# A change to a kernel

A Trainium2 kernel in Tile for eight cores. Each change is traced through the code before it is run; then its result is given, and at the end why.

## The inputs

From the reference program:

~~~python
kernel_name = 'mk_seq_preln_d1_jaxref_r4_c3c013'
~~~

The reference program's inputs, by name, type and shape, before any split over the cores:

~~~text
L0_attn_x: bfloat16 [4, 2048, 512]
L0_attn_time_maa_k: bfloat16 [1, 1, 512]
L0_attn_time_maa_v: bfloat16 [1, 1, 512]
L0_attn_time_maa_r: bfloat16 [1, 1, 512]
L0_attn_time_maa_g: bfloat16 [1, 1, 512]
L0_attn_time_decay: bfloat16 [32, 1]
L0_attn_time_faaaa: bfloat16 [32, 1]
L0_attn_Wr: bfloat16 [512, 512]
L0_attn_Wk: bfloat16 [512, 512]
L0_attn_Wv: bfloat16 [512, 512]
L0_attn_Wg: bfloat16 [512, 512]
L0_attn_Wo: bfloat16 [512, 512]
L0_attn_gamma: bfloat16 [512]
L0_attn_beta: bfloat16 [512]
L0_ffn_W0: bfloat16 [2048, 512]
L0_ffn_bias0: bfloat16 [2048]
L0_ffn_W1: bfloat16 [512, 2048]
L0_ffn_bias1: bfloat16 [512]
~~~

## The kernel

This version passes the check below.

~~~python
from concourse import mybir, bass
BF = mybir.dt.bfloat16
F32 = mybir.dt.float32
I32 = mybir.dt.int32
ALU = mybir.AluOpType
ACT = mybir.ActivationFunctionType
AX = mybir.AxisListType
P = 128
C = 512
NB = 4
NT = 8
H = 32
NF = 16
EPS_LN = 1e-5
EPS_GN = 1e-5 * 144
def input_shard_spec():
    return {}
def kernel(tc, ins, outs):
    nc = tc.nc
    ins = {k: v[tuple(slice(None) for _ in v.shape)] for k, v in ins.items()}
    outs = [o[tuple(slice(None) for _ in o.shape)] for o in outs]
    out = outs[0]
    V, S, G, PE = nc.vector, nc.scalar, nc.gpsimd, nc.tensor
    from contextlib import ExitStack
    with ExitStack() as es:
        sb = es.enter_context(tc.sbuf_pool(name="sb", bufs=1))
        wk = es.enter_context(tc.sbuf_pool(name="wk", bufs=2))
        ps = es.enter_context(tc.psum_pool(name="ps", bufs=1))
        dr = es.enter_context(tc.tile_pool(name="dr", bufs=1, space=bass.MemoryType.DRAM))
        es.enter_context(tc.manual_schedule(engines={mybir.EngineType.Pool}))
        es_early = ExitStack()
        ea = es_early.enter_context(tc.sbuf_pool(name="ea", bufs=1))
        tpb = ps.tile([P, 512], F32, name="tpb")
        half = [0]
        def pmm(name, tag="mm", dt=F32):
            if tag == "tp":
                half[0] ^= 1
                t = tpb[:, 256 * half[0]:256 * half[0] + 256]
                return t if dt == F32 else t.bitcast(dt)
            n = 512 * (1 if dt == F32 else 2)
            return ps.tile([P, n], dt, name=name, tag=tag, bufs={"mm": 3, "sc": 2, "y": 2}[tag])
        def x4(name):
            return ea.tile([P, NB, 512], BF, name=name, tag="x4", bufs=4)
        pid_s = nc.sync.partition_id()
        xf = ins["L0_attn_x"].flatten_outer_dims()
        x = sb.tile([P, NT, C], BF, name="x")
        xh = ea.tile([1, C], BF, name="xh")
        for q in range(4):
            src = xf[bass.ds(pid_s * 1024 + q * 256, 256), :].rearrange("(t p) c -> p t c", p=P)
            nc.sync.dma_start(x[:, 2 * q:2 * q + 2, :], src)
            if q == 0:
                nc.sync.dma_start(xh[:], xf[bass.ds((pid_s * 1024 + 8191) % 8192, 1), :])
        def wT_load(pool, name, nb_out, nb_in):
            t = pool.tile([P, nb_in, nb_out * P], BF, name="wT_" + name)
            nc.sync.dma_start_transpose(t[:], ins[name])
            return t
        td = ins["L0_attn_time_decay"].flatten()
        tdm = ea.tile([8, NB], BF, name="tdm")
        nc.gpsimd.dma_start(tdm[:], td.rearrange("(b h) -> h b", h=8))
        tdu = ea.tile([P, 2, H], BF, name="tdu")
        nc.gpsimd.dma_start(tdu[:, 0, :], td.partition_broadcast(P))
        nc.gpsimd.dma_start(tdu[:, 1, :], ins["L0_attn_time_faaaa"].flatten().partition_broadcast(P))
        vr = ea.tile([16, P], BF, name="vr")
        vr2 = ea.tile([24, P], BF, name="vr2")
        for i, n in enumerate(["time_maa_k", "time_maa_v", "time_maa_r", "time_maa_g"]):
            nc.scalar.dma_start(vr[4 * i:4 * i + 4, :], ins["L0_attn_" + n].flatten().rearrange("(b p) -> b p", p=P))
        wv_nat = x4("wv_nat")
        nc.scalar.dma_start(wv_nat[:], ins["L0_attn_Wv"].rearrange("(o p) c -> p o c", p=P))
        wkT = wT_load(ea, "L0_attn_Wk", 4, 4)
        wrT = wT_load(ea, "L0_attn_Wr", 4, 4)
        wgT = wT_load(ea, "L0_attn_Wg", 4, 4)
        woT = wT_load(sb, "L0_attn_Wo", 4, 4)
        w0T = wT_load(sb, "L0_ffn_W0", NF, 4)
        w1T = wT_load(sb, "L0_ffn_W1", 4, NF)
        first = ExitStack()
        first.enter_context(tc.manual_schedule(engines={mybir.EngineType.PE, mybir.EngineType.Activation, mybir.EngineType.DVE}))
        warm = sb.tile([P, 256], BF, name="warm")
        V.memset(warm[:], 0.5)
        ident = sb.tile([P, P], BF, name="ident")
        V.memset(ident[:], 1.0)
        blk = sb.tile([P, 8, 16], BF, name="blk")
        V.memset(blk[:], 1.0)
        sel = ea.tile([8, P], BF, name="sel")
        V.memset(sel[:], 1.0)
        It = ea.tile([P, 64], BF, name="It")
        V.memset(It[:], 1.0)
        alt = ea.tile([P, 4, 2], F32, name="alt")
        V.memset(alt[:, :, 0:1], 0.0)
        V.memset(alt[:, :, 1:2], 1.0)
        G.affine_select(out=ident[:], in_=ident[:], pattern=[[1, P]], compare_op=ALU.is_equal, fill=0.0, base=0, channel_multiplier=-1)
        G.affine_select(out=blk[:], in_=blk[:], pattern=[[-16, 8], [0, 16]], compare_op=ALU.is_ge, fill=0.0, base=0, channel_multiplier=1)
        G.affine_select(out=blk[:], in_=blk[:], pattern=[[16, 8], [0, 16]], compare_op=ALU.is_ge, fill=0.0, base=15, channel_multiplier=-1)
        G.affine_select(out=sel[:], in_=sel[:], pattern=[[1, P]], compare_op=ALU.is_ge, fill=0.0, base=0, channel_multiplier=-16)
        G.affine_select(out=sel[:], in_=sel[:], pattern=[[-1, P]], compare_op=ALU.is_ge, fill=0.0, base=15, channel_multiplier=16)
        pid_v = nc.vector.partition_id()
        hm = sb.tile([P, 1], F32, name="hm")
        V.tensor_copy(hm[:], alt[:].rearrange("p a b -> p (a b)")[:, bass.ds(pid_v, 1)])
        hmb = ea.tile([1, 1], BF, name="hmb")
        V.tensor_copy(hmb[:], hm[0:1, :])
        cen = ea.tile([P, P], BF, name="cen")
        V.scalar_tensor_tensor(cen[:], blk[:].rearrange("p a b -> p (a b)"), -1.0 / 16, ident[:], ALU.mult, ALU.add)
        par = sb.tile([P, 2], F32, name="par")
        V.tensor_reduce(par[:], blk[:, :, 0:1].rearrange("p (g two) o -> p two (g o)", two=2), AX.X, ALU.add)
        e63 = ea.tile([P, 1], F32, name="e63")
        c64 = ea.tile([P, 17], F32, name="c64")
        ci = ea.tile([P, 64], F32, name="ci")
        Et = ea.tile([P, 64], F32, name="Et")
        for q in range(2):
            r = slice(64 * q, 64 * q + 64)
            G.iota(e63[r, :], [[0, 1]], base=63, channel_multiplier=-1, allow_small_or_imprecise_dtypes=True)
            G.iota(Et[r, :], [[1, 64]], base=-1, channel_multiplier=-1, allow_small_or_imprecise_dtypes=True)
            G.affine_select(out=It[r, :], in_=It[r, :], pattern=[[1, 64]], compare_op=ALU.is_equal, fill=0.0, base=0, channel_multiplier=-1)
        for q in range(2):
            r = slice(64 * q, 64 * q + 64)
            G.affine_select(out=Et[r, :], in_=Et[r, :], pattern=[[1, 64]], compare_op=ALU.is_gt, fill=1e34, base=0, channel_multiplier=-1)
        G.iota(c64[:], [[64, 17]], base=0, channel_multiplier=0, allow_small_or_imprecise_dtypes=True)
        G.iota(ci[:], [[1, 64]], base=0, channel_multiplier=0, allow_small_or_imprecise_dtypes=True)
        v = sb.tile([P, NT, C], BF, name="v")
        nc.gpsimd.dma_start(vr2[0:4, :], ins["L0_attn_gamma"].rearrange("(b p) -> b p", p=P))
        nc.gpsimd.dma_start(vr2[4:8, :], ins["L0_attn_beta"].rearrange("(b p) -> b p", p=P))
        nc.gpsimd.dma_start(vr2[8:24, :], ins["L0_ffn_bias0"].rearrange("(b p) -> b p", p=P))
        b1bc = sb.tile([P, C], BF, name="b1bc")
        nc.gpsimd.dma_start(b1bc[:], ins["L0_ffn_bias1"].partition_broadcast(P))
        def rsqrt_steps(o, var, n, scale, eps, tag):
            v = wk.tile([P, n], F32, name="rs_v" + tag, bufs=2)
            b = wk.tile([P, n], F32, name="rs_b" + tag, bufs=2)
            y = wk.tile([P, n], F32, name="rs_y" + tag, bufs=2)
            y2 = wk.tile([P, n], F32, name="rs_z" + tag, bufs=2)
            yield V.tensor_scalar(v[:], var, 0.5 * scale, 0.5 * eps, ALU.mult, ALU.add)
            yield V.tensor_scalar(y[:].bitcast(I32), v[:].bitcast(I32), -0.5, 1597463007.0 - 4194304.0, ALU.mult, ALU.add)
            for src, dst in ((y[:], y2[:]), (y2[:], o)):
                if n == 1:
                    yield V.tensor_scalar(b[:], src, src, v[:], ALU.mult, ALU.mult)
                    yield V.tensor_scalar(dst, b[:], 1.5, src, ALU.subtract, ALU.mult)
                else:
                    yield V.tensor_tensor(b[:], src, src, ALU.mult)
                    yield V.tensor_tensor(b[:], b[:], v[:], ALU.mult)
                    yield V.scalar_tensor_tensor(dst, b[:], 1.5, src, ALU.subtract, ALU.mult)
        def weave(steps, work):
            work = list(work)
            for _ in steps:
                if work:
                    work.pop(0)()
            for fn in work:
                fn()
        lwrow = ea.tile([P, H], F32, name="lwrow")
        lwP = ea.tile([P, NB], F32, name="lwP")
        kwt = ea.tile([P, H, 16], BF, name="kwt")
        w64 = sb.tile([P, 17, NB], F32, name="w64")
        rwt = sb.tile([P, NB, 64], BF, name="rwt")
        vec = sb.tile([P, 40], F32, name="vec")
        def w64_table():
            for b in range(NB):
                S.activation(w64[:, :, b], c64[:], ACT.Exp, scale=lwP[:, b:b + 1])
        def rw_table():
            for b in range(NB):
                S.activation(rwt[:, b, :], ci[:], ACT.Exp, scale=lwP[:, b:b + 1])
        def late_vectors():
            vt2 = pmm("vt2", "tp", BF)
            PE.transpose(vt2[:, 0:24], vr2[:], ident[0:24, 0:24])
            V.tensor_copy(vec[:, 16:40], vt2[:, 0:24])
        def maa(i, b):
            return vec[:, 4 * i + b:4 * i + b + 1]
        wvT = ea.tile([P, NB, C], BF, name="wvT")
        def wv_centre(b):
            t = pmm("wvp")
            for o in range(4):
                PE.matmul(t[:, o * P:(o + 1) * P], wv_nat[:, o, b * P:(b + 1) * P], cen[:], start=True, stop=True)
            S.copy(wvT[:, b, :], t[:])
        O = 8
        xT = ea.tile([P, NB, 1024 + O], BF, name="xT")
        dT = ea.tile([P, NB, 1024], BF, name="dT")
        mv = ea.tile([P, NT + 1, 2], F32, name="mv")
        rst = ea.tile([P, NT + 1], F32, name="rst")
        V.memset(mv[:, 0, :], 1.0)
        xnh = ea.tile([1, C], BF, name="xnh")
        kT = sb.tile([P, NB, 1024], BF, name="kT")
        Sall = ea.tile([P, 17, NB, 32], F32, name="Sall")
        V.memset(Sall[:, 0], 0.0)
        D = sb.tile([P, 4, 8, 64], BF, name="D")
        xkvs, kvs = {}, {}
        dparts = {}
        def decay_a(g):
            lwg = lwrow[:].rearrange("p (b g q) -> p g b q", b=4, g=4, q=2)[:, g]
            da = wk.tile([P, 4, 2, 64], F32, name="da", tag="f2k", bufs=2)
            Eb = Et[:].unsqueeze(1).unsqueeze(1).to_broadcast([P, 4, 2, 64])
            G.tensor_tensor(da[:], lwg.unsqueeze(3).to_broadcast([P, 4, 2, 64]), Eb, ALU.mult)
            dparts["a", g] = da
        def decay_b(g):
            S.activation(D[:, g], dparts["a", g][:].rearrange("p b q i -> p (b q) i"), ACT.Exp)
        def decay_u(g):
            ug = tdu[:, 1, :].rearrange("p (b g q) -> p g b q", b=4, g=4, q=2)[:, g]
            Ib = It[:].unsqueeze(1).unsqueeze(1).to_broadcast([P, 4, 2, 64])
            ud = ea.tile([P, 4, 2, 64], BF, name="ud", bufs=3)
            G.tensor_tensor(ud[:], ug.unsqueeze(3).to_broadcast([P, 4, 2, 64]), Ib, ALU.mult)
            dparts[g] = ud
        def decay_table(g):
            V.tensor_tensor(D[:, g], D[:, g], dparts[g][:].rearrange("p b q i -> p (b q) i"), ALU.add)
        def stats(i):
            st = wk.tile([P, 6], F32, name="st", bufs=4)
            V.bn_stats(st[:], x[:, i, :])
            V.bn_aggr(mv[:, 1 + i, :], st[:])
        def halo_stats():
            sth = ea.tile([1, 6], F32, name="sth")
            V.bn_stats(sth[:], xh[:])
            V.bn_aggr(mv[0:1, 0, :], sth[:])
        def inv_std(q0, q1):
            c0 = 2 * q0 + (1 if q0 else 0)
            c1 = 2 * q1 + 3
            return rsqrt_steps(rst[:, c0:c1], mv[:, c0:c1, 1], c1 - c0, 1.0, EPS_LN, "lhmn"[q0])
        tps = {}
        def ln_apply(i):
            xi = ea.tile([P, C], BF, name="xn", bufs=3)
            V.tensor_scalar(xi[:], x[:, i, :], mv[:, 1 + i, 0:1], rst[:, 1 + i:2 + i], ALU.subtract, ALU.mult)
            tps[i] = xi
        def ln_transpose(q):
            tps["t", q] = tp = pmm("xtp", "mm", BF)
            for j, i in enumerate((2 * q, 2 * q + 1)):
                for b in range(NB):
                    PE.transpose(tp[:, b * 256 + j * P:b * 256 + (j + 1) * P], tps[i][:, b * P:(b + 1) * P], ident[:])
        def ln_copy(q):
            S.copy(xT[:, :, O + q * 256:O + (q + 1) * 256], tps["t", q][:].rearrange("p (b t) -> p b t", b=NB))
        def shift_diff(q, E):
            lo, hi = q * 256, (q + 1) * 256
            E.tensor_tensor(dT[:, :, lo:hi], xT[:, :, O + lo - 1:O + hi - 1], xT[:, :, O + lo:O + hi], ALU.subtract)
        def mix_alloc(q):
            xkv = x4("xkv")
            xkvs[q] = xkv[:, :, 0:256], xkv[:, :, 256:512]
        def k_mix(q):
            lo, hi = q * 256, (q + 1) * 256
            xk = xkvs[q][0]
            return ([lambda b=b: V.tensor_scalar(xk[:, b, :], dT[:, b, lo:hi], maa(0, b), None, ALU.mult) for b in range(NB)]
                    + [lambda: V.tensor_tensor(xk, xk, xT[:, :, O + lo:O + hi], ALU.add)])
        def v_mix(q):
            lo, hi = q * 256, (q + 1) * 256
            for b in range(NB):
                S.activation(xkvs[q][1][:, b, :], dT[:, b, lo:hi], ACT.Copy, scale=maa(1, b))
        def v_add(q):
            lo, hi = q * 256, (q + 1) * 256
            xv = xkvs[q][1]
            G.tensor_tensor(xv, xv, xT[:, :, O + lo:O + hi], ALU.add)
        def k_proj(q, m):
            lo, hi = q * 256, (q + 1) * 256
            t = pmm("kp")
            for mm in range(2):
                for b in range(NB):
                    PE.matmul(t[:, mm * 256:mm * 256 + 256], wkT[:, b, (m + mm) * P:(m + mm + 1) * P], xkvs[q][0][:, b, :], start=(b == 0), stop=(b == NB - 1))
            S.copy(kT[:, m:m + 2, lo:hi], t[:].rearrange("p (m t) -> p m t", m=2))
        def v_proj(q, j):
            i = 2 * q + j
            t = pmm("vp", "sc")
            for b in range(NB):
                PE.matmul(t[:], xkvs[q][1][:, b, j * P:(j + 1) * P], wvT[:, b, :], start=(b == 0), stop=(b == NB - 1))
            S.copy(v[:, i, :], t[:])
        def kw_transpose(i):
            kvs["t", i] = tk = pmm("tk", "tp", BF)
            for b in range(NB):
                PE.transpose(tk[:, b * P:(b + 1) * P], kT[:, b, i * P:(i + 1) * P], ident[:])
        def kw_scale(i):
            kw = wk.tile([P, C], BF, name="kw", bufs=3)
            V.tensor_tensor(kw[:], kvs["t", i][:, 0:C], kwt[:].rearrange("p h n -> p (h n)"), ALU.mult)
            kvs[i] = kw
        def kv_outer(q):
            kvs["kv", q] = kv = [pmm("kv", "y") for _ in range(2)]
            for j in range(2):
                i = 2 * q + j
                for p in range(16):
                    b, g = p // 4, p % 4
                    for h in range(2):
                        r = slice(64 * h, 64 * h + 64)
                        PE.matmul(kv[h][32 * g:32 * g + 32, j * 128 + b * 32:j * 128 + b * 32 + 32], kvs[i][r, 32 * p:32 * p + 32],
                                  v[r, i, 32 * p:32 * p + 32], start=True, stop=True, tile_position=(64 * h, 32 * g))
        def state_steps(q):
            for j in range(2):
                for h in range(2):
                    c = 4 * q + 2 * j + h
                    yield V.tensor_tensor(Sall[:, c + 1], Sall[:, c], w64[:, 1, :].unsqueeze(2).to_broadcast([P, NB, 32]), ALU.mult)
                    yield V.tensor_tensor(Sall[:, c + 1], Sall[:, c + 1], kvs["kv", q][h][:, j * 128:(j + 1) * 128].rearrange("p (b c) -> p b c", b=4), ALU.add)
        rT = sb.tile([P, NB, 1024], BF, name="rT")
        gT = sb.tile([P, NB, 1024], BF, name="gT")
        rg = {}
        def r_mix(hf):
            lo, hi = hf * 512, (hf + 1) * 512
            rg[0, hf] = xr = x4("xr")
            add = G.tensor_tensor
            if hf == 0:
                mul = [lambda b=b: V.tensor_scalar(xr[:, b, :], dT[:, b, lo:hi], maa(2, b), None, ALU.mult) for b in range(NB)]
            else:
                mul = [lambda b=b: S.activation(xr[:, b, :], dT[:, b, lo:hi], ACT.Copy, scale=maa(2, b)) for b in range(NB)]
            return (mul
                    + [lambda: add(xr[:], xr[:], xT[:, :, O + lo:O + hi], ALU.add)])
        def g_mix(hf):
            lo, hi = hf * 512, (hf + 1) * 512
            rg[1, hf] = xg = x4("xg")
            if hf == 0:
                mul = [lambda b=b: V.tensor_scalar(xg[:, b, :], dT[:, b, lo:hi], maa(3, b), None, ALU.mult) for b in range(NB)]
            else:
                mul = [lambda b=b: S.activation(xg[:, b, :], dT[:, b, lo:hi], ACT.Copy, scale=maa(3, b)) for b in range(NB)]
            return (mul + [lambda: (G if hf else V).tensor_tensor(xg[:], xg[:], xT[:, :, O + lo:O + hi], ALU.add)])
        def run(fns):
            for fn in fns:
                fn()
        def rg_proj(k, hf, m):
            w = wgT if k else wrT
            rg["t", k, hf, m] = t = pmm("rgp")
            for b in range(NB):
                PE.matmul(t[:], w[:, b, m * P:(m + 1) * P], rg[k, hf][:, b, :], start=(b == 0), stop=(b == NB - 1))
        def rg_copy(k, hf, m):
            lo, hi = hf * 512, (hf + 1) * 512
            if k:
                S.activation(gT[:, m, lo:hi], rg["t", k, hf, m][:], ACT.Silu)
            else:
                S.copy(rT[:, m, lo:hi], rg["t", k, hf, m][:])
        wps = pmm("wps", "y")
        def warm_up(n):
            for _ in range(n):
                PE.matmul(wps[:, 0:256], warm[:, 0:P], warm[:], start=True, stop=True)
        warm_up(26)
        S.activation(lwrow[:], tdu[:, 0, :], ACT.Exp)
        lp = pmm("lp", "tp")
        PE.matmul(lp[:, 0:NB], sel[:], tdm[:], start=True, stop=True)
        S.activation(lwP[:], lp[:, 0:NB], ACT.Exp)
        stats(0)
        stats(1)
        halo_stats()
        weave(inv_std(0, 0), [lambda: V.tensor_scalar(lwrow[:], lwrow[:], 1e4, 1e-30, ALU.min, ALU.max),
                              lambda: V.tensor_scalar(lwrow[:], lwrow[:], -1.0, None, ALU.mult),
                              lambda: V.tensor_scalar(lwP[:], lwP[:], 1e4, -1.0, ALU.min, ALU.mult)])
        decay_a(0)
        decay_a(1)
        for b in range(3):
            wv_centre(b)
        S.activation(kwt[:], lwrow[:].unsqueeze(2).to_broadcast([P, H, 16]), ACT.Exp, scale=e63[:])
        ln_apply(0)
        ln_apply(1)
        V.tensor_scalar(xnh[:], xh[:], mv[0:1, 0, 0:1], rst[0:1, 0:1], ALU.subtract, ALU.mult)
        ln_transpose(0)
        hp = pmm("hp", "tp")
        for b in range(NB):
            PE.matmul(hp[:, b:b + 1], xnh[0:1, b * P:(b + 1) * P], hmb[0:1, 0:1], start=True, stop=True)
        ln_copy(0)
        wv_centre(3)
        vt = pmm("vt", "tp", BF)
        PE.transpose(vt[:, 0:16], vr[:], ident[0:16, 0:16])
        warm_up(28)
        decay_b(0)
        decay_b(1)
        decay_u(0)
        decay_u(1)
        decay_a(2)
        decay_a(3)
        stats(2)
        stats(3)
        V.tensor_copy(xT[:, :, O - 1:O], hp[:, 0:NB].unsqueeze(2))
        V.tensor_copy(vec[:, 0:16], vt[:, 0:16])
        mix_alloc(0)
        weave(inv_std(1, 1), [lambda: shift_diff(0, V)] + k_mix(0))
        v_mix(0)
        v_add(0)
        decay_u(2)
        ln_apply(2)
        ln_apply(3)
        k_proj(0, 0)
        ln_transpose(1)
        ln_copy(1)
        k_proj(0, 2)
        stats(4)
        stats(5)
        mix_alloc(1)
        weave(inv_std(2, 2), [lambda: shift_diff(1, V)] + k_mix(1))
        v_mix(1)
        v_add(1)
        v_proj(0, 0)
        v_proj(0, 1)
        ln_apply(4)
        ln_apply(5)
        stats(6)
        stats(7)
        kw_transpose(0)
        kw_transpose(1)
        kw_scale(0)
        kw_scale(1)
        w64_table()
        k_proj(1, 0)
        ln_transpose(2)
        ln_copy(2)
        k_proj(1, 2)
        mix_alloc(2)
        weave(inv_std(3, 3), [lambda: shift_diff(2, V)] + k_mix(2))
        v_mix(2)
        v_add(2)
        v_proj(1, 0)
        v_proj(1, 1)
        kw_transpose(2)
        kw_transpose(3)
        kv_outer(0)
        weave(state_steps(0), [lambda: ln_apply(6), lambda: ln_apply(7), lambda: kw_scale(2), lambda: kw_scale(3), lambda: decay_table(0)])
        decay_u(3)
        k_proj(2, 0)
        ln_transpose(3)
        ln_copy(3)
        k_proj(2, 2)
        mix_alloc(3)
        run([lambda: shift_diff(3, V)] + k_mix(3))
        v_mix(3)
        v_add(3)
        kv_outer(1)
        v_proj(2, 0)
        v_proj(2, 1)
        decay_b(2)
        decay_b(3)
        kw_transpose(4)
        kw_transpose(5)
        xr0 = r_mix(0)
        weave(state_steps(1), xr0[:2] + [lambda: kw_scale(4), lambda: kw_scale(5)] + xr0[2:])
        k_proj(3, 0)
        k_proj(3, 2)
        kv_outer(2)
        rw_table()
        weave(state_steps(2), [lambda g=g: decay_table(g) for g in (1, 2, 3)])
        v_proj(3, 0)
        v_proj(3, 1)
        kw_transpose(6)
        kw_transpose(7)
        kw_scale(6)
        kw_scale(7)
        rg_proj(0, 0, 0)
        rg_copy(0, 0, 0)
        kv_outer(3)
        xg0 = g_mix(0)
        xr1 = r_mix(1)
        weave(state_steps(3), xg0)
        xr1[0]()
        for m in (1, 2, 3):
            rg_proj(0, 0, m)
            rg_copy(0, 0, m)
            xr1[m]()
        Sx = ea.tile([P, 9, NB * 32], BF, name="Sx")
        Sme = ea.tile([P, NB * 32], BF, name="Sme")
        V.tensor_copy(Sme[:], Sall[:, 16].rearrange("p b c -> p (b c)"))
        V.memset(Sx[:, 0], 0.0)
        late_vectors()
        with tc.collective(replica_groups=[list(range(8))], shared_outs=[Sx[:]], sems=1) as cc:
            n = cc.remote_dma_broadcast_einops(Sx[:, 1:9, :], Sme[:], remote_sem=cc.sems[0], repeat="R p f -> S p R f")
            cc.wait_inc(cc.sems[0], n, acquire=[Sx[:]])
        Sin = ea.tile([P, NB, 32], F32, name="Sin")
        sc3 = sb.tile([P, 16, NB, 32], BF, name="sc3")
        sc2s = {}
        def take_state():
            marks["Sin"] = name_of(V.tensor_scalar(Sin[:].rearrange("p b c -> p (b c)"), Sx[:].rearrange("p r f -> p (r f)")[:, bass.ds(pid_v * 128, 128)], hm[:], None, ALU.mult))
        def states_a(c, E):
            sc2s[c] = sc2 = wk.tile([P, 4, NB, 32], F32, name="sc2", tag="f2k", bufs=2)
            E.tensor_tensor(sc2[:], w64[:, c:c + 4, :].unsqueeze(3).to_broadcast([P, 4, NB, 32]),
                            Sin[:].unsqueeze(1).to_broadcast([P, 4, NB, 32]), ALU.mult)
        def states_b(c, E):
            E.tensor_tensor(sc3[:, c:c + 4], sc2s[c][:], Sall[:, c:c + 4], ALU.add)
        smask = blk[:].rearrange("p a b -> p (a b)").rearrange("p (g c) -> p g c", g=4)
        x1s, zTs = {}, {}
        marks = {}
        NOSYNC = mybir.DependencyInfo(mybir.DependencyClass.NoSync, mybir.DependencyReason.DATA)
        def name_of(inst):
            return (inst.ins if hasattr(inst, "ins") else inst).name
        def hold(inst, mark):
            if mark in marks:
                tc.add_manual_dep(inst.ins if hasattr(inst, "ins") else inst, marks[mark], NOSYNC, reason="earlier tiles first")
        def attn(i, t0, when=None):
            ts = slice(i * P, (i + 1) * P)
            L = {}
            rTi = rT[:, :, ts].rearrange("p b (q i) -> p b q i", q=2)
            out = []
            def at(key, t):
                def put(fn):
                    out.append((when[key] if when and key in when else t0 + t, fn))
                    return fn
                return put
            for s in range(2):
                @at(f"rAB{s}", -2.4 + 0.6 * s)
                def _(s=s):
                    if s == 0:
                        L["rAB"] = wk.tile([P, NB, 2, 2, 64], BF, name="rAB", bufs=2)
                    if i < 1:
                        V.tensor_scalar(L["rAB"][:, :, :, s, :], rTi, par[:, s:s + 1], None, ALU.mult)
                    else:
                        m = S.activation(L["rAB"][:, :, :, s, :], rTi, ACT.Copy, scale=par[:, s:s + 1])
                        if i >= 3:
                            hold(m, "zt0")
            @at("rw", -1.5)
            def _():
                L["rw"] = wk.tile([P, NB, 2, 64], BF, name="rw", bufs=2)
                m = V.tensor_tensor(L["rw"][:], rTi, rwt[:].unsqueeze(2).to_broadcast([P, NB, 2, 64]), ALU.mult)
                if i >= 3:
                    hold(m, "x2_1")
            for g in range(4):
                @at(f"sc{g}", 0.5 * g if g < 2 else 0.2 + 0.6 * (g - 1))
                def _(g=g):
                    L["t", g] = t = pmm("scp", "sc")
                    for q in range(2):
                        for b in range(NB):
                            c = 2 * i + q
                            PE.matmul(t[64 * q:64 * q + 64, b * 128:(b + 1) * 128], kT[32 * g:32 * g + 32, b, c * 64:c * 64 + 64],
                                      L["rAB"][32 * g:32 * g + 32, b, q].rearrange("p a i -> p (a i)"), start=True, stop=True,
                                      tile_position=(32 * g, 64 * q))
                @at(f"m{g}", 0.6 + 0.6 * g)
                def _(g=g):
                    L[g] = a = wk.tile([P, NB, 2, 64], BF, name="attm", bufs=5)
                    m = V.tensor_tensor(a[:].rearrange("p b q i -> p (b q) i"), L["t", g][:].rearrange("p (h i) -> p h i", i=64), D[:, g], ALU.mult)
                    if i == 3:
                        hold(m, "x2_1")
            @at("sbd", -1.0)
            def _():
                L["sbd"] = sbd = wk.tile([P, 2, NB, 4, 32], BF, name="sbd", bufs=2)
                (G if i == 3 else V).tensor_tensor(sbd[:].rearrange("p q b g c -> p (q b) g c"),
                                sc3[:, 2 * i:2 * i + 2].rearrange("p q b c -> p (q b) c").unsqueeze(2).to_broadcast([P, 8, 4, 32]),
                                smask.unsqueeze(1).to_broadcast([P, 8, 4, 32]), ALU.mult)
            for gs, t in (((0, 1), 3.2), ((2, 3), 3.8)):
                @at(f"av{gs[0]}", t)
                def _(gs=gs):
                    if gs[0] == 0:
                        L["yp"] = pmm("yp", "y")
                    for g in gs:
                        for b in range(NB):
                            for s in range(2):
                                h = 8 * b + 2 * g + s
                                for q in range(2):
                                    r = slice(64 * q, 64 * q + 64)
                                    PE.matmul(L["yp"][r, h * 16:h * 16 + 16], L[g][r, b, s, :], v[r, i, h * 16:h * 16 + 16], start=(h == 0), stop=False,
                                              tile_position=(64 * q, 64 * q), skip_group_check=True)
            @at("inter", 4.4)
            def _():
                for b in range(NB):
                    for q in range(2):
                        PE.matmul(L["yp"][64 * q:64 * q + 64, b * P:(b + 1) * P], L["rw"][:, b, q],
                                  L["sbd"][:, q, b].rearrange("p g c -> p (g c)"), start=False, stop=True, tile_position=(0, 64 * q),
                                  skip_group_check=True)
            @at("ysq", 4.9)
            def _():
                L["ysq"] = wk.tile([P, C], F32, name="ysq", tag="f2k", bufs=2)
                S.activation(L["ysq"][:], L["yp"][:], ACT.Square)
            @at("ysb", 5.4)
            def _():
                L["ysb"] = wk.tile([P, C], BF, name="ysb", bufs=2)
                S.copy(L["ysb"][:], L["yp"][:])
            @at("vs", 5.6)
            def _():
                L["vs"] = wk.tile([P, H], F32, name="vs", bufs=2)
                L["rs"] = wk.tile([P, H], F32, name="rs", bufs=2)
                V.tensor_reduce(L["vs"][:], L["ysq"][:].rearrange("p (h n) -> p h n", n=16), AX.X, ALU.add)
                L["gn"] = rsqrt_steps(L["rs"][:], L["vs"][:], H, 1.0 / 16, EPS_GN, "g")
            for k in range(8):
                at(f"gn{k}", 6.4 + 0.22 * k)(lambda: next(L["gn"]))
            @at("yn", 8.5)
            def _():
                L["yn"] = yn = wk.tile([P, C], BF, name="yn", bufs=2)
                marks[f"yn{i}"] = name_of(V.tensor_tensor(yn[:].rearrange("p (h n) -> p h n", n=16), L["ysb"][:].rearrange("p (h n) -> p h n", n=16),
                                L["rs"][:].unsqueeze(2).to_broadcast([P, H, 16]), ALU.mult))
            @at("gt", 9.2)
            def _():
                L["ty"] = ty = pmm("ty", "tp", BF)
                for b in range(NB):
                    PE.transpose(ty[:, b * P:(b + 1) * P], L["yn"][:, b * P:(b + 1) * P], ident[:])
            for b in range(NB):
                @at(f"zn{b}", 9.7 + 0.35 * b)
                def _(b=b):
                    if b == 0:
                        L["zn"] = wk.tile([P, NB, P], BF, name="zn", bufs=2)
                    S.activation(L["zn"][:, b, :], L["ty"][:, b * P:(b + 1) * P], ACT.Identity, bias=vec[:, 20 + b:21 + b], scale=vec[:, 16 + b:17 + b])
            @at("z", 11.2)
            def _():
                L["z"] = wk.tile([P, NB, P], BF, name="z", bufs=2)
                V.tensor_tensor(L["z"][:], L["zn"][:], gT[:, :, ts], ALU.mult)
            @at("op", 11.8)
            def _():
                L["o"] = o = pmm("op", "y")
                for b in range(NB):
                    PE.matmul(o[:], L["z"][:, b, :], woT[:, b, :], start=(b == 0), stop=(b == NB - 1))
            @at("x1", 13.0)
            def _():
                L["x1"] = wk.tile([P, C], BF, name="x1", bufs=2)
                V.tensor_tensor(L["x1"][:], L["o"][:], x[:, i, :], ALU.add)
            @at("st", 13.7)
            def _():
                L["st"] = wk.tile([P, 6], F32, name="st2", bufs=2)
                V.bn_stats(L["st"][:], L["x1"][:])
            @at("mv", 14.4)
            def _():
                L["mv"] = wk.tile([P, 2], F32, name="mv2", bufs=2)
                V.bn_aggr(L["mv"][:], L["st"][:])
                L["rs2"] = wk.tile([P, 1], F32, name="rs2", bufs=2)
                L["ln"] = rsqrt_steps(L["rs2"][:], L["mv"][:, 1:2], 1, 1.0, EPS_LN, "2")
            for k in range(6):
                at(f"ln{k}", 14.6 + 0.22 * k)(lambda: next(L["ln"]))
            @at("x1b", 15.5)
            def _():
                x1s[i] = wk.tile([P, C], BF, name="x1b", bufs=5)
                (G if i < 2 else V).tensor_tensor(x1s[i][:], L["x1"][:], b1bc[:], ALU.add)
            @at("x2", 16.7)
            def _():
                L["x2"] = wk.tile([P, C], BF, name="x2", bufs=2)
                marks[f"x2_{i}"] = name_of(V.tensor_scalar(L["x2"][:], L["x1"][:], L["mv"][:, 0:1], L["rs2"][:], ALU.subtract, ALU.mult))
            @at("tz", 17.2)
            def _():
                if i % 2 == 0:
                    zTs[i // 2] = wk.tile([P, NB, 256], BF, name="zT", bufs=2)
                L["tz"] = tz = pmm("tz", "tp", BF)
                for b in range(NB):
                    PE.transpose(tz[:, b * P:(b + 1) * P], L["x2"][:, b * P:(b + 1) * P], ident[:])
            @at("zt", 17.6)
            def _():
                marks[f"zt{i}"] = name_of(S.copy(zTs[i // 2][:, :, (i % 2) * P:(i % 2 + 1) * P], L["tz"][:, 0:512].rearrange("p (b t) -> p b t", b=NB)))
            return out
        la, pieces, cc = None, None, None
        of = out.flatten_outer_dims().rearrange("(r t p) c -> r t p c", r=8, t=NT)
        NDR = 2
        LAST = NT - 1
        def send(k, i, ot, c0, c1):
            sem = cc.sems[k]
            n = cc.remote_dma_broadcast_einops(pieces[k][:], ot[:, c0:c1], remote_sem=sem, repeat="R p f -> S R p f" if k < NDR else "R p f -> S p R f")
            cc.wait_inc(sem, n, acquire=[pieces[k][:]])
            nc.sync.dma_start(of[:, i] if k < NDR else of[:, i, :, c0:c1].rearrange("r p c -> p r c"), pieces[k][:])
        def ffn(tiles):
            L = {}
            n = P * len(tiles)
            zo = (tiles[0] % 2) * P
            def up(f):
                if f == 0:
                    L["h"] = la.tile([P, NF, 256], BF, name="hT", bufs=2)
                L["t", f] = t = pmm("fp")
                for b in range(NB):
                    PE.matmul(t[:, 0:n], w0T[:, b, f * P:(f + 1) * P], zTs[tiles[0] // 2][:, b, zo:zo + n], start=(b == 0), stop=(b == NB - 1))
            def gelu(f):
                S.activation(L["h"][:, f, 0:n], L["t", f][:, 0:n], ACT.Gelu, bias=vec[:, 24 + f:25 + f])
            def down(s, k, c0, c1):
                if k == 0:
                    L["e", s, c0] = pmm("ep")
                    if c0 == 0:
                        L["ot", s] = wk.tile([P, C], BF, name="ot", bufs=2)
                for f in range(4 * k, 4 * k + 4):
                    PE.matmul(L["e", s, c0][:, c0:c1], L["h"][:, f, s * P:(s + 1) * P], w1T[:, f, c0:c1], start=(f == 0), stop=(f == NF - 1))
            def finish(s, c0, c1):
                i = tiles[s]
                V.tensor_tensor(L["ot", s][:, c0:c1], L["e", s, c0][:, c0:c1], x1s[i][:, c0:c1], ALU.add)
                send(i if c0 == 0 else NT, i, L["ot", s], c0, c1)
            work = [(0.0021 * n, lambda f=f: up(f), 0.1, lambda f=f: gelu(f)) for f in range(NF)]
            for s, i in enumerate(tiles):
                for c0, c1 in ([(0, C)] if i < LAST else [(0, 256), (256, 512)]):
                    work += [(1.05 * (c1 - c0) / C, lambda s=s, k=k, c0=c0, c1=c1: down(s, k, c0, c1), 0.1,
                              (lambda s=s, c0=c0, c1=c1: finish(s, c0, c1)) if k == 3 else None) for k in range(4)]
            return work
        units = []
        def spread(work, t0, t1):
            total = sum(w[0] for w in work)
            t = 0.0
            for w in work:
                units.append((t0 + (t1 - t0) * t / total, w[1]))
                t += w[0]
                if len(w) > 2 and w[3]:
                    units.append((t0 + (t1 - t0) * t / total + w[2], w[3]))
        def chain(key, n, t0, dt=0.22):
            return {f"{key}{k}": t0 + dt * k for k in range(n)}
        first_tiles = [
            dict(rAB0=0.0, rAB1=0.3, sc0=0.6, sc1=0.7, m0=1.0, m1=1.6, sc2=2.0, sc3=2.1, m2=2.5, m3=3.1, rw=3.2, av0=4.9, av2=5.0, sbd=5.9, inter=5.95,
                 ysq=7.0, ysb=7.5, vs=8.0, **chain("gn", 8, 8.6, 0.25), yn=10.6, gt=11.2, **chain("zn", 4, 11.6, 0.25), z=13.2, op=13.4, x1=14.6,
                 st=15.2, mv=16.6, **chain("ln", 6, 16.9), x1b=17.0, x2=18.6, tz=18.9, zt=19.3),
            dict(rAB0=0.1, rAB1=0.4, sc0=5.6, sc1=5.7, m0=6.6, m1=7.2, rw=7.3, sc2=7.3, sc3=8.0, m2=8.7, m3=9.6, av0=10.0, av2=10.5, sbd=11.2, inter=11.5,
                 ysq=13.0, ysb=13.4, vs=13.6, **chain("gn", 8, 14.2, 0.25), yn=16.3, gt=17.2, **chain("zn", 4, 17.6, 0.25), z=19.2, op=19.55, x1=20.8,
                 st=21.4, mv=22.1, **chain("ln", 6, 22.2), x1b=22.3, x2=23.7, tz=24.0, zt=24.3),
            dict(rAB0=8.6, rAB1=9.2, rw=19.35, sc0=11.25, sc1=11.27, m0=11.9, m1=12.5, sc2=13.45, sc3=13.46, m2=19.3, m3=19.4, av0=20.5, av2=20.55, sbd=19.45,
                 inter=21.0, ysq=21.6, ysb=22.1, vs=24.0, **chain("gn", 8, 24.6), yn=26.5)]
        for i, t0 in enumerate([0.0, 0.0, 18.2, 24.6, 33.0, 46.0, 59.0, 71.0]):
            units += attn(i, t0, first_tiles[i] if i < 3 else None)
        units += [(4.0, take_state), (4.2, lambda: states_a(0, V)), (4.8, lambda: states_b(0, V))]
        for k in (1, 2, 3):
            units += [(8.6 + 2 * k, lambda k=k: states_a(4 * k, G)), (9.6 + 2 * k, lambda k=k: states_b(4 * k, G))]
        units += [(0.2, xr1[4])]
        xg1 = g_mix(1)
        units += [(4.3 + 0.6 * k, fn) for k, fn in enumerate(xg1)]
        for k, hf, ts in ((1, 0, (-0.2, 0.8, 2.3, 3.4)), (0, 1, (7.35, 8.1, 9.0, 10.6)), (1, 1, (12.0, 14.5, 16.0, 17.4))):
            for m, t in enumerate(ts):
                units += [(t, lambda k=k, hf=hf, m=m: rg_proj(k, hf, m)), (t + 1.15, lambda k=k, hf=hf, m=m: rg_copy(k, hf, m))]
        for tiles, t0, t1 in (((0,), 24.7, 33.0), ((1,), 33.0, 49.0), ((2, 3), 49.0, 75.0), ((4, 5), 75.0, 94.0), ((6,), 94.0, 103.0), ((7,), 103.0, 112.0)):
            spread(ffn(tiles), t0, t1)
        units.sort(key=lambda u: u[0])
        cces = ExitStack()
        for t, fn in units:
            if t >= 24.5:
                first.close()
            if la is None and t >= 24.6:
                es_early.close()
                la = es.enter_context(tc.sbuf_pool(name="la", bufs=1))
                pieces = [dr.tile([8, P, C], BF, name=f"piece{i}") if i < NDR else la.tile([P, 8, C if i < LAST else 256], BF, name=f"piece{i}")
                          for i in range(NT + 1)]
                cc = cces.enter_context(tc.collective(replica_groups=[list(range(8))], shared_outs=[p[:] for p in pieces], sems=NT + 1))
            fn()
        cces.close()
~~~

## The check

Each version is built for the chip and then run in the instruction-level simulator with its race detector on. The run must end, and the outputs must be finite and agree with the reference within bounds. A version can fail by a data race, a semaphore race, a deadlock, NaN or inf, wrong values, a read of memory that it has not written, or a refusal by the build. The simulator fills memory that was never written with NaN and refuses most reads of bytes that still belong to an earlier tile. Tile gives a tile its slot at its first write; tiles of one tag take their slots in the order in which the code first writes them, while other ready work may be reordered; a deadlock over slots is found when the kernel is built.

## Change 1, to the kernel above

~~~diff
--- before.py
+++ after.py
@@ -456,6 +456,8 @@
             E.tensor_tensor(sc3[:, c:c + 4], sc2s[c][:], Sall[:, c:c + 4], ALU.add)
         smask = blk[:].rearrange("p a b -> p (a b)").rearrange("p (g c) -> p g c", g=4)
         x1s, zTs = {}, {}
+        def zoff(i):
+            return P if i in (2, 4, 6) else 0
         marks = {}
         NOSYNC = mybir.DependencyInfo(mybir.DependencyClass.NoSync, mybir.DependencyReason.DATA)
         def name_of(inst):
@@ -599,14 +601,16 @@
                 marks[f"x2_{i}"] = name_of(V.tensor_scalar(L["x2"][:], L["x1"][:], L["mv"][:, 0:1], L["rs2"][:], ALU.subtract, ALU.mult))
             @at("tz", 17.2)
             def _():
-                if i % 2 == 0:
-                    zTs[i // 2] = wk.tile([P, NB, 256], BF, name="zT", bufs=2)
+                if i in (0, 1, 3, 5, 7):
+                    zTs[i] = wk.tile([P, NB, 256], BF, name="zT", bufs=2)
+                    if i in (1, 3, 5):
+                        zTs[i + 1] = zTs[i]
                 L["tz"] = tz = pmm("tz", "tp", BF)
                 for b in range(NB):
                     PE.transpose(tz[:, b * P:(b + 1) * P], L["x2"][:, b * P:(b + 1) * P], ident[:])
             @at("zt", 17.6)
             def _():
-                marks[f"zt{i}"] = name_of(S.copy(zTs[i // 2][:, :, (i % 2) * P:(i % 2 + 1) * P], L["tz"][:, 0:512].rearrange("p (b t) -> p b t", b=NB)))
+                marks[f"zt{i}"] = name_of(S.copy(zTs[i][:, :, zoff(i):zoff(i) + P], L["tz"][:, 0:512].rearrange("p (b t) -> p b t", b=NB)))
             return out
         la, pieces, cc = None, None, None
         of = out.flatten_outer_dims().rearrange("(r t p) c -> r t p c", r=8, t=NT)
@@ -620,15 +624,17 @@
         def ffn(tiles):
             L = {}
             n = P * len(tiles)
-            zo = (tiles[0] % 2) * P
             def up(f):
                 if f == 0:
                     L["h"] = la.tile([P, NF, 256], BF, name="hT", bufs=2)
-                L["t", f] = t = pmm("fp")
+                if f % 2 == 0 or n > P:
+                    L["t"] = pmm("fp")
+                o = n * (f % 2) if n == P else 0
+                L["t", f] = t = L["t"][:, o:o + n]
                 for b in range(NB):
-                    PE.matmul(t[:, 0:n], w0T[:, b, f * P:(f + 1) * P], zTs[tiles[0] // 2][:, b, zo:zo + n], start=(b == 0), stop=(b == NB - 1))
+                    PE.matmul(t, w0T[:, b, f * P:(f + 1) * P], zTs[tiles[0]][:, b, 0:n], start=(b == 0), stop=(b == NB - 1))
             def gelu(f):
-                S.activation(L["h"][:, f, 0:n], L["t", f][:, 0:n], ACT.Gelu, bias=vec[:, 24 + f:25 + f])
+                S.activation(L["h"][:, f, 0:n], L["t", f], ACT.Gelu, bias=vec[:, 24 + f:25 + f])
             def down(s, k, c0, c1):
                 if k == 0:
                     L["e", s, c0] = pmm("ep")
@@ -677,7 +683,9 @@
         for k, hf, ts in ((1, 0, (-0.2, 0.8, 2.3, 3.4)), (0, 1, (7.35, 8.1, 9.0, 10.6)), (1, 1, (12.0, 14.5, 16.0, 17.4))):
             for m, t in enumerate(ts):
                 units += [(t, lambda k=k, hf=hf, m=m: rg_proj(k, hf, m)), (t + 1.15, lambda k=k, hf=hf, m=m: rg_copy(k, hf, m))]
-        for tiles, t0, t1 in (((0,), 24.7, 33.0), ((1,), 33.0, 49.0), ((2, 3), 49.0, 75.0), ((4, 5), 75.0, 94.0), ((6,), 94.0, 103.0), ((7,), 103.0, 112.0)):
+        gload = ea.tile([P, 1], F32, name="gload")
+        units.append((18.6, lambda: S.activation(gload[:], vec[:, 0:1], ACT.Gelu)))
+        for tiles, t0, t1 in (((0,), 24.7, 36.0), ((1, 2), 36.0, 58.0), ((3, 4), 58.0, 80.0), ((5, 6), 80.0, 102.0), ((7,), 102.0, 112.0)):
             spread(ffn(tiles), t0, t1)
         units.sort(key=lambda u: u[0])
         cces = ExitStack()
~~~

### Trace

1. Hunks in order.
 - `zoff(i)`: 128 for i = 2, 4, 6, otherwise 0.
 - `tz`/`zt`: tag `zT` (bufs=2) is allocated for i = 0, 1, 3, 5, 7. Names 2, 4, 6 alias 1, 3, 5.
 - `up`/`gelu`: the `fp` tiles (tag `mm`, 3 banks) hold two f values when n = 128. The rhs becomes `zTs[tiles[0]][:, b, 0:n]`.
 - `gload`: a new `ea` tile [128,1] F32, plus one Gelu activation at 18.6.
 - FFN groups become (0), (1,2), (3,4), (5,6), (7) with new times.

2. zT names and columns. Tile 0 writes columns 0:128 of its own tile, and `ffn((0,))` reads 0:128. Tile 1 writes 0:128 and tile 2 writes 128:256 of the same tile; the group reads `zTs[1][:, b, 0:256]`. Tiles 3/4 and 5/6 do the same. Tile 7 writes and reads 0:128. The unwritten halves of tiles 0 and 7 are never read.

3. Is every zT half written in code order before its group reads it? The `zt` times are 19.3, 24.3, 18.2+17.6 = 35.8, 42.2, 50.6, 63.6, 76.6 and 88.6. Group starts are 24.7, 36.0, 58, 80 and 102. The tightest is tile 2: its dict stops at `yn=26.5`, so `tz` falls to 35.4 and `zt` to 35.8, before `up(0)` at 36.0. The others have 5 or more units to spare. Tile therefore sees a read after a write in each case.

4. Slots of zT. First writes run 0, 1, 3, 5, 7, giving slots 0, 1, 0, 1, 0.
 - Tile 3 needs the ups of `ffn((0,))` finished. Their work is 16·0.2688 = 4.30 of 8.50, so they end near 30.4, before 42.2.
 - Tile 5 needs the ups of (1,2), which total 8.60 of 17.0 and end near 47.1, before 63.6.
 - Tile 7 needs the ups of (3,4), which end near 69.1, before 88.6.
 Every earlier reader precedes the new first write in code, so no slot cycle appears.

5. Other wk tags under the new times. `x1b` has 5 slots. Tile 5's at 61.5 reuses tile 0's, last read at 36.1. Tile 6's at 74.5 reuses tile 1's, finished near 52.7. Tile 7's at 86.5 reuses tile 2's, finished at 58.1. `ot` still goes in tile order 0..7, and so do `cc.sems[0..8]` and `pieces`: `finish` takes `i = tiles[s]`, and only tile 7 sends two column ranges, under indices 7 and 8. `hT` gets one tile per group; group g+2 first writes after group g's downs.

6. Paired PSUM bank, n = 128. At f=0, `L["t"] = pmm("fp")` and o=0; at f=1 the same tile with o=128; f=2 takes a new tile; f=15 has o=128. The key `"t"` differs from `("t", f)`. For n=256 each f gets a new tile and columns 0:256. The operand `t` is a slice, legal for both matmul and activation, and 128 or 256 F32 columns stay inside one 2 KiB bank.

7. Does `start=True` of `up(1)` destroy `up(0)`? The Trainium skill's PSUM page says the first matmul of a group clears the bits of the whole bank, not its data; harm follows only if another group in that bank is still open. `up(0)` issues b=0..3 with `stop` at b=3 before `up(1)` issues its first. TensorE matmuls complete in program order by the same skill's TensorE page. What remains is whether the scheduler can move `up(1)`, b=0 among `up(0)`'s four, since PE is no longer manual after 24.5. All eight write one bank of one tile, where Tile gives TensorE instructions queue order, so their order is kept.

8. Does Gelu read the bank while PE writes its other half? `spread` puts `gelu(f)` at the end of f plus 0.1, hence the code order is up(0), up(1), gelu(0), up(2), gelu(1). PE writing at 128:256 and ACT reading at 0:128 share bank and quadrants, which would collide unordered. Both views belong to one tile, and Tile orders any two engines on the same bank of a tensor, so gelu(0) waits for up(1). After gelu(1) nothing writes that tile until release. With three slots the next pairs take other banks, and no wait points backwards.

9. Does `down` read `h` too early? `down(k=0)` comes just before `gelu(15)` in code but reads f = 0..3. k=3 reads f = 12..15 more than three work steps later, after `gelu(15)`. This closes for both widths.

10. `gload` operands. `vec[:, 0:1]` is written by `V.tensor_copy(vec[:, 0:16], vt[:, 0:16])` long before 18.6. The activation reads SBUF F32 and writes SBUF F32. It follows the last Silu copy at 17.4+1.15 = 18.55. Following Copy, Square and Identity activations work in any table set, or a load is placed by the compiler. The result is never read. `es_early.close()` comes at 24.6, after the write, and `la` reuse waits for that release.

11. Space, bytes per partition, 32-byte padding.
 - sb: x, v, kT, rT, gT 40960; woT 4096; w0T+w1T 32768; D+sc3 8192; b1bc 1024; warm, ident, blk 1024; rwt 512; w64 288; vec 160; hm+par 64. Total 89088.
 - wk: rs_* 2304, st 128, f2k 4096, kw 3072, rAB 4096, rw 2048, attm 5120, sbd 4096, ysb/yn/zn/z/x1/x2/ot 14336, vs+rs 512, small stats 192, x1b 5120, zT 4096. Total 49216.
 - ea: x4 16384, three weights 12288, wvT 4096, xT 8256, dT 8192, Sall 8704, ud+xn 6144, Sx 2304, xh+xnh+kwt 3072, the remaining small ones 3136. Total 72576, plus gload 32.
 The sum is 210912 against about 212,800, so about 1,900 remain. `la` holds 16384 + 40960 + 8192 = 65536, less than `ea`. The zT tile size and slot count did not grow.

12. The manual marks. `zt{i}` and `x2_{i}` are still set under the same names and times; `hold(m, "zt0")` for i=3 at 22.2 follows 19.3. No edge was reversed.

13. Weighing. No certain fault was found. The riskiest new access is the paired `fp` bank, where a second group's `start` and a Gelu read share the bank; the closing lines are `stop=(b == NB - 1)` before the next `up`, together with Tile's same-bank ordering. Next is tile 2's half of zT, closed by 35.8 before 36.0. The forecast is a pass.

Verdict before the run: it passes the check (chance of passing: 85 in 100).

### Result

The version passed the check.

## Why change 1 passed

A near version read memory that it had not written, or went out of bounds:

~~~text
concourse.bass_interp.WorkerFailure: Worker process crashed during simulation: 1 (exit code 1), 2 (exit code 1), 3 (exit code 1), 4 (exit code 1), 5 (exit code 1), 6 (exit code 1), 7 (exit code 1), 8 (exit code 1)
Worker 1 raised RuntimeError: Attempt to read data for sbuf tensor zT_1648 (id: 187) accessed memory that's partially uninitialized
(The other workers' errors are in this exception's `raised`, and on stderr.)
~~~

From that version to this one:

~~~diff
--- before.py
+++ after.py
@@ -686,5 +686,5 @@
         gload = ea.tile([P, 1], F32, name="gload")
         units.append((18.6, lambda: S.activation(gload[:], vec[:, 0:1], ACT.Gelu)))
-        for tiles, t0, t1 in (((0,), 24.7, 33.0), ((1, 2), 33.0, 56.0), ((3, 4), 56.0, 80.0), ((5, 6), 80.0, 102.0), ((7,), 102.0, 112.0)):
+        for tiles, t0, t1 in (((0,), 24.7, 36.0), ((1, 2), 36.0, 58.0), ((3, 4), 58.0, 80.0), ((5, 6), 80.0, 102.0), ((7,), 102.0, 112.0)):
             spread(ffn(tiles), t0, t1)
         units.sort(key=lambda u: u[0])
~~~

The tight place is the second half of the shared `zT` tile. Tile 1 fills columns 0:128 and tile 2 fills 128:256, since `zoff(2)` is `P`. `up` reads both at once through `zTs[tiles[0]][:, b, 0:n]` with n = 256. The units are sorted by time and called in that order, and a reader called before the writer gets no dependency on it (the deciding rule, from the code and Tile's access tracking).

Tile 2's `zt` falls at 18.2 + 17.6 = 35.8. The entry `((1, 2), 36.0, 58.0)` puts `up(0)` at 36.0, so the copy is traced first and the read waits for it.

The near version had `((1, 2), 33.0, 56.0)`. Its work totals 17.0 over 23 units, so `up(0)` to `up(3)` fall at 33.0, 33.7, 34.5 and 35.2, all before 35.8. They read columns 128:256 unwritten. The message names `zT_1648` as "partially uninitialized", which fits a tile with only tile 1's half filled; it names no instruction, but only the times differ between the two versions, and under the near version's times (1, 2) is the only group whose first reads come before a `zt` that fills columns they read.

The shared `fp` bank holds as long as the fourth matmul of `up(0)` is issued before the first of `up(1)`, as the code order has it. By the Trainium skill's PSUM page, `first_mm` clears bits and not data.

On a chip. No chip run of this version is shown, and a pass in the simulator leaves that open.

The trace in hindsight. The forecast was right. Step 3 decided it, by setting tile 2's 35.8 against 36.0.
Step 3 is false in "The others have 5 or more units to spare": tile 6's copy is at 76.6 and its group starts at 80.0, which leaves 3.4.
Step 9 is false in "more than three work steps later": `down` with k = 3 is exactly the third item after k = 0. `gelu(15)` still precedes k = 1.
Step 10 rested on Square being in any table set. The byte sums of step 11 recount to 210912.

To carry over. When tiles are regrouped so that one read spans halves written by two producers, compare the later producer's place in the sorted unit list with the group's first read, for every group.
